# A change to a kernel

A Trainium2 kernel in raw Bass. Each change is traced through the code before it is run; then its result is given, and at the end why.

## The inputs

From the reference program:

~~~python
kernel_name = 'mk_adaln_attn_ffn_d1_seqx_r8_5a3939'
~~~

The reference program's inputs, by name, type and shape:

~~~text
x: float32 [32, 32, 512]
itok_B_0_30: int32 [32]
itok_B_0_7: int32 [32]
L0_cond_weights: float32 [32, 32, 32]
L0_attn_wq: float32 [512, 512]
L0_attn_wk: float32 [512, 512]
L0_attn_wv: float32 [512, 512]
L0_attn_wo: float32 [512, 512]
L0_cond2_W: float32 [512, 512]
L0_cond2_Wr: float32 [8, 512]
L0_cond2_A: float32 [8, 16, 512]
L0_cond2_B: float32 [8, 512, 16]
L0_ffn_up: float32 [16, 32, 128]
L0_ffn_down: float32 [16, 128, 32]
L0_ffn_perm: int32 [512]
~~~

## The kernel

This version passes the check below. Parts that the changes do not touch are left out, as marked.

~~~python
from contextlib import ExitStack
import numpy as np
import concourse.bass as bass
from concourse import mybir
F32 = mybir.dt.float32
F32R = mybir.dt.float32r
I32 = mybir.dt.int32
U32 = mybir.dt.uint32
BF16 = mybir.dt.bfloat16
ALU = mybir.AluOpType
ACT = mybir.ActivationFunctionType
AX_X = mybir.AxisListType.X
P = 128
B, T, D = 32, 32, 512
NH, HD = 32, 16
E, R = 8, 16
FH, FD, FM = 16, 32, 128
LANG_BIAS, SCALING = 5.0, 2.0
KC = D // P
TILES = B * T // P
BT = P // T
GT = 2
G = TILES // GT
N = GT * P
HC = P // HD
HG = HC // 2
XS = 2
# ... lines 28 to 55 left out
def build(nc, x, xT, who, wcond, wq, wk, wv, wo, w2b, wr, wa, up, down, perm, consts, cols, rows, out):
    ctx = ExitStack()
    with ctx:
        def sb(name, shape, dt=F32):
            return ctx.enter_context(nc.sbuf_tensor(name, shape, dt))
        def sem(name):
            return ctx.enter_context(nc.semaphore(name))
        WT = {n: sb(f"{n}T", [P, 2, KC, D], F32R) for n in ("wq", "wk", "wv", "wo", "w2")}
        aT = sb("aT", [P, 2, KC, P], F32R)
        rT = sb("rT", [P, KC, T])
        bT = sb("bT", [P, 2, D], F32R)
# ... lines 67 to 81 left out
        x1 = sb("x1", [P, 2, KC, N], F32R)
        xt = sb("xt", [P, 2, KC, N])
        hg = sb("hg", [P, 2, N], F32R)
        y = sb("y", [P, KC, N])
        x2 = sb("x2", [P, KC, N])
# ... lines 87 to 99 left out
        WB = D + P
        raw_w2b = [xt[:, 1, :, :].rearrange("p c n -> p (c n)")[:, 0:WB]] + [kbd1[:, WB * c:WB * c + WB]
                                                                            for c in range(KC - 1)]
        raw_a = rows_of(x2[:, 0:2, :].rearrange("p a n -> p (a n)"))
# ... lines 104 to 106 left out
        unperm, y2 = WT["wq"][:, 0, :, :], xc
# ... lines 108 to 113 left out
        def pbd_of(g, t, i):
            return kbd_pbd[i] if (g, t) == (G - 1, 1) else pbd[:, i, :, :, :]
        def pT(i):
            return pr[:, (i - 1) % 5, :, :]
# ... lines 118 to 143 left out
        full = {r: [sem(f"{r}{i}_full") for i in range(n)] for r, n in BANKS.items()}
        free = {r: [sem(f"{r}{i}_free") for i in range(n)] for r, n in BANKS.items()}
        def A(g, k):
            return "A", 8 * g + k
# ... lines 148 to 158 stand in the diff
                F_AT[name] = len(F_AT)
        f_fill(("w2", 0), ("w2", 1), ("w2", 2), ("b", 0), ("w2", 3))
        def f_ffn(g):
            f_fill((g, "LR"), (g, "LH"), (g, "W", 0), (g, "LT"), (g, "W", 1), (g, "GTR"))
            f_fill(*((g, "UP", r, j) for r in range(2) for j in range(4)))
        for _g in range(G):
            if _g:
                f_ffn(_g - 1)
            f_fill((_g, "WO", 0), (_g, "WO", 1))
        f_ffn(G - 1)
        f_fill((G - 1, "UN", 0), (G - 1, "UN", 1))
        def Fi(*name):
            return "F", F_AT[name]
        def vz_of(g, t):
            return vz[:, (GT * g + t) % 3, :, :]
        def prep(name, k=0):
            return Fi(name, k)
        def wait_rope(eng, g, i):
# ... lines 177 to 184 left out
        def bank(item):
            r, n = item
            return rings[r][n % BANKS[r]]
# ... lines 188 to 191 left out
        def wait_free(eng, item):
            r, n = item
            if n >= BANKS[r]:
                eng.wait_ge(free[r][n % BANKS[r]], n // BANKS[r])
        def wait_full(eng, item):
            r, n = item
            eng.wait_ge(full[r][n % BANKS[r]], n // BANKS[r] + 1)
        def wait_read(eng, item):
            r, n = item
            eng.wait_ge(free[r][n % BANKS[r]], n // BANKS[r] + 1)
# ... lines 202 to 213 left out
        def wait_pv(eng, n):
            tile, c = n // 4, n % 4
            if c == 3:
                wait_full(eng, PVi(tile // GT, tile % GT))
            else:
                eng.wait_ge(pv_done, 3 * tile + c + 1)
        def s_full(item):
            return full[item[0]][item[1] % BANKS[item[0]]]
        def s_free(item):
            return free[item[0]][item[1] % BANKS[item[0]]]
# ... lines 224 to 226 left out
        d_seq, d_rows = sem("d_seq"), sem("d_rows")
        d_wq2 = sem("d_wq2")
        d_xt = [sem(f"d_xt{g}") for g in range(G)]
        d_x1 = [sem(f"d_x1_{g}") for g in range(G)]
        d_up, d_dn, d_wgs, d_wg = sem("d_up"), sem("d_dn"), sem("d_wgs"), [sem(f"d_wg{t}") for t in range(GT)]
        w_hi, w_lo, wo_lo = sem("w_hi"), sem("w_lo"), sem("wo_lo")
        d_out = [sem(f"d_out{g}") for g in range(G)]
        idx_ready = sem("idx_ready")
        setup = sem("setup")
        wbd_ready = sem("wbd_ready")
# ... lines 237 to 243 stand in the diff
        kbd_v, kbd_p, scored = sem("kbd_v"), sem("kbd_p"), sem("scored")
        maxed, exped = sem("maxed"), sem("exped")
# ... lines 246 to 252 stand in the diff
        gap, gexp = sem("gap"), sem("gexp")
        hg_hi, hg_ready = sem("hg_hi"), sem("hg_ready")
        x_d = x.rearrange("(g t b) c d -> g (b c) t d", g=G, t=GT)
# ... lines 256 to 259 left out
        def _(sp):
# ... lines 261 to 308 left out
            for i in range(2):
                at = slice(2 * i, 2 * i + 2)
# ... lines 311 to 315 left out
        def _(pool):
# ... lines 317 to 334 left out
            def rope(g, i):
# ... lines 336 to 343 left out
            def k_blocks(g, t, c):
# ... lines 345 to 356 left out
            def kbd_zeros(t):
                wait_full(pool, S_scores(G - 1, 2 * t + 1))
                pool.memset(kbd[:, t, :, :, :], 0.0).then_inc(kbd_zero, 1)
            def wo_los():
                for h in range(2):
                    rows = slice(2 * h, 2 * h + 2)
# ... lines 363 to 377 stand in the diff
                pool.tensor_tensor(pr[:, i, :, :], pr[:, i, :, :],
                                   mx[:, i, :].unsqueeze(2).to_broadcast([P, NH // 2, T]),
                                   ALU.mult).then_inc(normed, 1)
# ... lines 381 to 389 left out
            for i in range(3):
                rope(0, i)
            for t in range(GT):
                for c in range(2):
                    k_blocks(0, t, c)
# ... lines 395 to 420 stand in the diff
                pe.matmul(dst, hi_l, hi_r, start=start, stop=False, skip_group_check=skip)
                pe.matmul(dst, hi_l, lo_r, start=False, stop=False, skip_group_check=skip)
                return pe.matmul(dst, lo_l, hi_r, start=False, stop=stop, skip_group_check=skip)
            def prep_w2(k):
                it = prep("w2", k)
                wait_free(pe, it)
                for c in range(KC):
                    last = pe.transpose(bank(it)[:, P * c:P * c + P], raw_w2b[c][:, P * k:P * k + P], ident)
                last.then_inc(s_full(it), 1)
            def prep_b():
                it = prep("b")
                wait_free(pe, it)
                for c in range(KC):
                    last = pe.transpose(bank(it)[:, P * c:P * c + P], raw_w2b[c][:, D:WB], ident)
                last.then_inc(s_full(it), 1)
            def cond(g, t):
# ... lines 437 to 442 left out
                for c in range(KC):
                    for r, it in enumerate(its):
                        rows = slice(P // 2 * r, P // 2 * r + P // 2)
                        at = P * c + P // 2 * t
                        last = pe.matmul(bank(it)[:, at:at + P // 2], xs[rows, g % XS, t, P * c:P * c + P],
# ... lines 448 to 450 left out
            def qk(g, name, first, i):
                W = WT[name]
# ... lines 453 to 457 left out
                for h in range(2):
                    c = 2 * i + h
                    for k in range(KC):
                        if g == 0 and c == 0 and k % 2 == 0:
                            wait_w(pe, name, k // 2 + 1)
                        last = mm3(bank(it)[:, N * h:N * h + N],
# ... lines 464 to 466 left out
            def v(g, t):
                it = A(g, V + t)
                wait_free(pe, it)
                W = WT["wv"]
                for k in range(KC):
                    last = mm3(bank(it)[:, :], xc[:, 0, k, P * t:P * t + P], xc[:, 1, k, P * t:P * t + P],
                               W[:, 0, k, :], W[:, 1, k, :], k == 0, k == KC - 1)
                last.then_inc(s_full(it), 1)
            def scores(g, t):
# ... lines 476 to 486 left out
                for c in range(KC):
                    wait_kbd(pe, g, t, c)
                    for b in range(BT):
                        at = P * t + T * b
                        for r in range(2):
                            rows = slice(P // 2 * r, P // 2 * r + P // 2)
                            last = pe.matmul(bank(its[r])[T * b:T * b + T, P * c:P * c + P],
                                             qr[rows, c, at:at + T], kbd[rows, t, c, b, :], start=False, stop=True,
                                             skip_group_check=True)
                            if c == KC - 1 and b == BT - 1:
                                last.then_inc(s_full(its[r]), 1)
                    if c < KC - 1:
                        last.then_inc(scored, 1)
            def pv(g, t, c):
                it = PVi(g, t)
                if c == 0:
# ... lines 503 to 511 stand in the diff
                                         vz_of(g, t)[:, 4 * c + j, HD * e:HD * e + 2 * HD],
                                         pbd_of(g, t, c // 2)[:, HC * (c % 2) + 2 * j + e, :, :],
                                         start=(e == 0), stop=(e == 1), skip_group_check=True)
                last.then_inc(pv_done if c < KC - 1 else s_full(it), 1)
            def wo_proj(g, i):
                it = Fi(g, "WO", i)
# ... lines 518 to 520 left out
                W, o = WT["wo"], attn
                for h in range(2):
                    c = 2 * i + h
                    for k in range(KC):
                        last = mm3(bank(it)[:, N * h:N * h + N],
# ... lines 526 to 547 stand in the diff
                wait_read(pe, Fi(g, "LR"))
                for t in range(GT):
                    last = pe.matmul(bank(it)[:, E * t:E * t + E], lg[:, P * t:P * t + P], con("pick"),
                                     start=True, stop=True)
                last.then_inc(s_full(it), 1)
            def turn_gates(g):
                it = Fi(g, "GTR")
                wait_free(pe, it)
                pe.wait_ge(gex_ready, g + 1)
                for t in range(GT):
# ... lines 558 to 569 stand in the diff
                it = Fi(g, "W", i)
                pe.wait_ge(hg_ready, g + 1)
                for h in range(2):
                    c = 2 * i + h
                    last = mm3(bank(it)[:, N * h:N * h + N], bT[:, 0, P * c:P * c + P], bT[:, 1, P * c:P * c + P],
                               hg[:, 0, :], hg[:, 1, :], False, h == 1, skip=True)
                last.then_inc(s_full(it), 1)
            def ffn_up(g, r):
                wait_read(pe, Fi(g, "W", r))
                for c in (2 * r, 2 * r + 1):
                    for j in range(4):
                        it = Fi(g, "UP", r, j)
                        if c % 2 == 0:
                            wait_free(pe, it)
                        at = slice(FD * j, FD * j + FD)
                        last = pe.matmul(bank(it)[:, N * (c % 2):N * (c % 2) + N], upw[at, c, :], x2[at, c, :],
                                         start=True, stop=True)
                        if c % 2:
                            last.then_inc(s_full(it), 1)
            def ffn_down(g, c):
                it = S_down(g, c // 2)
                if c % 2 == 0:
                    wait_free(pe, it)
                    for j in range(4):
                        wait_read(pe, Fi(g, "UP", c // 2, j))
                for j in range(4):
                    last = pe.matmul(bank(it)[32 * j:32 * j + 32, N * (c % 2):N * (c % 2) + N],
                                     dn[:, 4 * c + j, :], act[:, c // 2, j, c % 2, :],
# ... lines 598 to 617 stand in the diff
            qk(0, "wq", Q, 0)
            qk(0, "wq", Q, 1)
# ... lines 620 to 627 left out
            scores(0, 0)
            prep_w2(KC - 1)
# ... lines 630 to 651 stand in the diff
                        pv(g, 0, c)
                if g:
                    experts_lora(g - 1, 0)
                    experts_lora(g - 1, 1)
                if g == 0:
                    pv(0, 0, 0)
# ... lines 658 to 669 left out
                elif more:
# ... lines 671 to 675 left out
                    ffn_up(g - 1, 1)
                    pv(g, 0, 2)
                    pv(g, 0, 3)
                    v(g + 1, 0)
# ... lines 680 to 691 stand in the diff
                    pv(g, 1, 0)
                    pv(g, 1, 1)
                    ffn_down(g - 1, 0)
                    ffn_down(g - 1, 1)
                    pv(g, 1, 2)
                    pv(g, 1, 3)
                    ffn_down(g - 1, 2)
                    ffn_down(g - 1, 3)
# ... lines 700 to 707 stand in the diff
                    wait_w(pe, "a", 1)
# ... lines 709 to 732 stand in the diff
                return sc.activation(dst, src, ACT.Copy)
            def w_his(name, src, dst, landed):
                for h, got in enumerate(landed):
                    if got is not None:
                        sc.wait_ge(got, 16)
                    rows = slice(KC // len(landed) * h, KC // len(landed) * h + KC // len(landed))
                    copy(dst[:, 0, rows, :], src[:, rows, :]).then_inc(w_hi, 1)
            def blocks(g):
                sc.wait_ge(d_wgs, 16)
                for r in range(2):
                    wait_full(sc, A(g - 1, COND + r))
                for b in range(2):
                    i = sc.activation(wbd[:, :, b, :], wg[:, GT * g:GT * g + GT, :], ACT.Copy,
                                      scale=con("pair")[:, b:b + 1])
                i.then_inc(wbd_ready, 1)
# ... lines 748 to 754 left out
            def v_out(g, t):
# ... lines 756 to 763 left out
            def exp(g, i):
                wait_read(sc, S_scores(g, i))
                sc.activation(pr[:, i, :, :], pr[:, i, :, :], ACT.Exp, scale=float(HD) ** -0.5
                              ).then_inc(exped, 1)
            def gate_exp(g):
                sc.wait_ge(gap, g + 1)
                sc.activation(odds, odds, ACT.Exp).then_inc(gexp, 1)
            def gelu_table(g):
                sc.activation(unused[:, g:g + 1], con("pos"), ACT.Gelu)
            def h_out(g):
                it = Fi(g, "LH")
                wait_full(sc, it)
                copy(hs, bank(it)[:, 0:N]).then_inc(s_free(it), 1)
# ... lines 777 to 789 stand in the diff
            def split_hi(it, dst, s):
                wait_full(sc, it)
                copy(dst, bank(it)[:, :].rearrange("p (c n) -> p c n", n=dst.shape[-1])).then_inc(s, 1)
            def gelu(g, r):
                for j in range(4):
                    it = Fi(g, "UP", r, j)
                    wait_full(sc, it)
                    if g and j == 0:
# ... lines 798 to 809 stand in the diff
                if g:
                    sc.wait_ge(d_out[g - 1], 16 * KC)
                copy(y[:, 2 * i:2 * i + 2, :], bank(it)[:, :].rearrange("p (c n) -> p c n", n=N)
                     ).then_inc(s_free(it), 1)
# ... lines 814 to 819 stand in the diff
                split_hi(PVi(g, t), attn[:, 0, :, P * t:P * t + P], o_hi)
            def x1_out(g, i):
                wait_read(sc, Fi(g, "WO", i))
                copy(x1[:, 0, 2 * i:2 * i + 2, :], xt[:, g % 2, 2 * i:2 * i + 2, :]).then_inc(x1_hi, 1)
            sc.dma_start(ids[:, :, :], who).then_inc(d_ids, 16)
            sc.dma_start(permc[:, :], perm).then_inc(d_permc, 16)
# ... lines 826 to 837 left out
            exp(0, 0)
            v_out(0, 1)
            exp(0, 1)
            cond_hi(1, 0)
            cond_hi(1, 1)
# ... lines 843 to 887 stand in the diff
                    cond_hi(g + 2, 0)
                x1_out(g, 1)
                if g + 2 < G:
                    cond_hi(g + 2, 1)
# ... lines 892 to 902 stand in the diff
            def step(ins):
                steps[0] += 1
                ins.then_inc(setup, 1)
                ve.wait_ge(setup, steps[0])
            def split_lo(it, hi, lo, s_hi, n_hi):
                ve.wait_ge(s_hi, n_hi)
                src = bank(it)[:, 0:hi.free_size()]
                if len(hi.shape) == 3:
                    src = src.rearrange("p (c n) -> p c n", n=hi.shape[-1])
                wait_full(ve, it)
                ve.tensor_tensor(lo, src, hi.bitcast(F32), ALU.subtract).then_inc(s_free(it), 1)
            def w_los(name, src, dst, n, halves=(0, 1)):
                for h in halves[:n]:
                    rows = slice(KC // n * h, KC // n * h + KC // n)
                    ve.wait_ge(w_hi, W_AT[name] + h + 1)
                    ve.tensor_tensor(dst[:, 1, rows, :], src[:, rows, :], dst[:, 0, rows, :].bitcast(F32),
                                     ALU.subtract).then_inc(w_lo, 1)
            def w2_los(*ks):
                for k in ks:
                    split_lo(prep("w2", k), WT["w2"][:, 0, k, :], WT["w2"][:, 1, k, :], prep_hi,
                             k + 1 if k < KC - 1 else KC + 1)
# ... lines 924 to 934 left out
            def blocks(g):
                ve.wait_ge(d_wgs, 16)
                for r in range(2):
                    wait_full(ve, A(g - 1, COND + r))
                for b in range(2):
                    i = ve.tensor_scalar(wbd[:, :, b, :], wg[:, GT * g:GT * g + GT, :],
                                         con("pair")[:, b:b + 1], None, ALU.mult)
                i.then_inc(wbd_ready, 1)
            def rope(g, i):
# ... lines 944 to 952 left out
                half = HD // 2
# ... lines 954 to 967 left out
            def k_blocks(g, t, c):
# ... lines 969 to 980 left out
            def max_shift(g, i):
# ... lines 982 to 987 left out
                ve.tensor_tensor(pr[:, i, :, :], src, mx[:, i, :].unsqueeze(2).to_broadcast([P, NH // 2, T]),
                                 ALU.subtract).then_inc(s_free(it), 1)
            def sums(g, i):
                n = 4 * g + i
                ve.wait_ge(exped, n + 1)
                ve.tensor_reduce(sm[:, i, :], pr[:, i, :, :], AX_X, ALU.add).then_inc(summed, 1)
                ve.wait_ge(summed, n + 1)
                ve.reciprocal(mx[:, i, :], sm[:, i, :]).then_inc(recip, 1)
            def turn(g, i):
                ve.wait_ge(normed, 4 * g + i + 1)
# ... lines 998 to 1012 stand in the diff
                o = attn
                split_lo(PVi(g, t), o[:, 0, :, at], o[:, 1, :, at], o_hi, GT * g + t + 1)
            def add_x(g, i):
                it = Fi(g, "WO", i)
                half = xt[:, g % 2, 2 * i:2 * i + 2, :]
                wait_full(ve, it)
                ve.wait_ge(d_xt[g], 16)
                ve.tensor_tensor(half, bank(it)[:, :].rearrange("p (c n) -> p c n", n=N), half, ALU.add
                                 ).then_inc(s_free(it), 1)
            def x1_lo(g, i):
                at = slice(2 * i, 2 * i + 2)
                ve.wait_ge(x1_hi, 2 * g + i + 1)
                ve.tensor_tensor(x1[:, 1, at, :], xt[:, g % 2, at, :], x1[:, 0, at, :].bitcast(F32), ALU.subtract
                                 ).then_inc(x1_low, 1)
            def unpermuter():
                wait_full(ve, A(G - 1, Q + 1))
                ve.wait_ge(d_cols, 16)
# ... lines 1030 to 1037 stand in the diff
                wait_full(ve, it)
                ve.tensor_tensor(half, bank(it)[:, :].rearrange("p (c n) -> p c n", n=N), half, ALU.add
                                 ).then_inc(s_free(it), 1)
            def logits_out(g):
                it = Fi(g, "LR")
                wait_full(ve, it)
                ve.tensor_copy(lg, bank(it)[:, 0:N]).then_inc(s_free(it), 1)
# ... lines 1045 to 1066 left out
            def gates_out(g):
# ... lines 1068 to 1071 left out
                for t in range(GT):
                    last = ve.tensor_scalar(gex[:, t, :, :], top[:, t, :].unsqueeze(2).to_broadcast([P, E, R]),
                                            inverse[:, t:t + 1], SCALING, ALU.mult, ALU.mult)
                last.then_inc(gex_ready, 1)
            def gate_h(g):
# ... lines 1077 to 1123 left out
            w2_los(1)
            cond_lo(1, 0)
            turn(0, 0)
            cond_lo(1, 1)
            turn(0, 1)
# ... lines 1129 to 1192 stand in the diff
                    rope(g + 1, 3)
                    k_blocks(g + 1, 0, 0)
                    k_blocks(g + 1, 0, 2)
                    o_lo(g, 0)
                    k_blocks(g + 1, 1, 0)
# ... lines 1198 to 1221 stand in the diff
        "L0_cond2_Wr", "L0_cond2_A", "L0_ffn_up", "L0_ffn_down", "L0_ffn_perm"]
def laid_out(inputs):
    a = {n: np.asarray(inputs[n]) for n in inputs}
    a["xT"] = a["x"].reshape(G, N, KC, P).transpose(0, 3, 2, 1)
# ... lines 1226 to 1261 left out
~~~

## The check

Each version is built for the chip and then run in the instruction-level simulator with its race detector on. The run must end, and the outputs must be finite and agree with the reference within bounds. A version can fail by a data race, a semaphore race, a deadlock, NaN or inf, wrong values, a read of memory that it has not written, or a refusal by the build. The simulator fills memory that was never written with NaN and refuses most reads of bytes that still belong to an earlier tile.

## Change 1, to the kernel above

~~~diff
--- before.py
+++ after.py
@@ -148,11 +148,17 @@
         def S_at(g):
             return 8 * g - 2 if g else 0
         def S_scores(g, i):
+            if g == G - 1:
+                return ("A", 8 * G + i) if i < 2 else ("S", S_at(g) + i - 2)
             return "S", S_at(g) + i
         def PVi(g, t):
+            if g == G - 1:
+                return "A", 8 * G + 2 + t
             return "S", S_at(g) + 4 + (2 if g else 1) * t
         def S_down(g, h):
-            return "S", S_at(g + 1) + (5 + 2 * h if g + 1 < G else h)
+            if g + 1 < G - 1:
+                return "S", S_at(g + 1) + 5 + 2 * h
+            return "S", S_at(G - 1) + 2 * (g - (G - 2)) + 2 + h
         F_AT = {}
         def f_fill(*names):
             for name in names:
@@ -237,7 +243,8 @@
         vz_zero = sem("vz_zero")
         prep_hi = sem("prep_hi")
         rows_ready = sem("rows_ready")
-        d_cols, unperm_ready, y_hi = sem("d_cols"), sem("unperm_ready"), sem("y_hi")
+        d_cols, unperm_ready = sem("d_cols"), sem("unperm_ready")
+        y_hi, y_low = sem("y_hi"), sem("y_low")
         xc_hi = sem("xc_hi")
         rot_shuf, rot_sin, roped = sem("rot_shuf"), sem("rot_sin"), sem("roped")
         rot_v, roped_v = sem("rot_v"), sem("roped_v")
@@ -246,7 +253,7 @@
         mask_ready = sem("mask_ready")
         summed, recip, normed, turned = sem("summed"), sem("recip"), sem("normed"), sem("turned")
         pbd_zero, pbd_a, pv_done = sem("pbd_zero"), sem("pbd_a"), sem("pv_done")
-        pbd_v, kbd_zero = sem("pbd_v"), sem("kbd_zero")
+        pbd_v, pbd_p, kbd_zero = sem("pbd_v"), sem("pbd_p"), sem("kbd_zero")
         o_hi = sem("o_hi")
         x1_hi, x1_low = sem("x1_hi"), sem("x1_low")
         gstep, gex_ready = sem("gstep"), sem("gex_ready")
@@ -363,15 +370,25 @@
                     pool.wait_ge(w_hi, W_AT["wo"] + h + 1)
                     pool.tensor_tensor(WT["wo"][:, 1, rows, :], raw["wo"][:, rows, :],
                                        WT["wo"][:, 0, rows, :].bitcast(F32), ALU.subtract).then_inc(wo_lo, 1)
-            def add_rows(g):
-                pool.wait_ge(rows_ready, G - 1)
-                pool.wait_ge(d_x1[g], 16)
-                for c in range(KC):
+            def add_rows(g, *cs):
+                if cs[0] == 0:
+                    pool.wait_ge(rows_ready, G - 1)
+                    pool.wait_ge(d_x1[g], 16)
+                for c in cs:
                     wait_read(pool, S_down(g, c // 2))
                     pool.indirect_dma_start(out=out, out_offset=bass.IndirectOffsetOnAxis(
                                                 ap=row_at[:, g, c:c + 1], axis=0),
                                             in_=y[:, c, :], in_offset=None, compute_op=ALU.add
                                             ).then_inc(d_out[g], 16)
+            def probs_half(i):
+                pool.wait_ge(normed, 4 * G)
+                if i:
+                    pool.wait_ge(pbd_p, 2 * i)
+                pool.wait_ge(turned, 4 * (G - 1) + i + 3)
+                pool.wait_ge(kbd_zero, i + 1)
+                for b in range(2, BT):
+                    at = slice(T * b, T * b + T)
+                    pool.tensor_copy(pbd_of(G - 1, 1, i)[at, :, b, :], pT(2 + i)[at, :, :]).then_inc(pbd_p, 1)
             def norm(g, i):
                 n = 4 * g + i
                 pool.wait_ge(recip, n + 1)
@@ -395,26 +412,36 @@
             wait_w(pool, "wq")
             pool.memset(pbd[:, 0, :, :, :], 0.0).then_inc(pbd_zero, 1)
             for g in range(G):
-                if g == G - 1:
-                    kbd_zeros(0)
-                norm(g, 0)
-                norm(g, 1)
-                if g == G - 1:
-                    kbd_zeros(1)
+                more = g + 1 < G
+                if more:
+                    norm(g, 0)
+                    norm(g, 1)
                 if g == 0:
                     wo_los()
-                if g + 1 < G:
+                if more:
                     rope(g + 1, 0)
                 norm(g, 2)
                 norm(g, 3)
-                if g + 1 < G:
+                if more:
                     for i in range(1, 4):
                         rope(g + 1, i)
                     for t in range(GT):
                         k_blocks(g + 1, t, 1)
                         k_blocks(g + 1, t, 3)
-                if g:
-                    add_rows(g - 1)
+                else:
+                    probs_half(0)
+                    probs_half(1)
+                    add_rows(g - 1, 0, 1, 2, 3)
+                if g + 2 == G:
+                    add_rows(g - 1, 0, 1)
+                    kbd_zeros(0)
+                    add_rows(g - 1, 2)
+                    norm(G - 1, 0)
+                    norm(G - 1, 1)
+                    add_rows(g - 1, 3)
+                    kbd_zeros(1)
+                elif g and more:
+                    add_rows(g - 1, 0, 1, 2, 3)
         @block.tensor
         def _(pe):
             def mm3(dst, hi_l, lo_l, hi_r, lo_r, start, stop, skip=False):
@@ -503,9 +530,11 @@
                     wait_free(pe, it)
                     wait_read(pe, A(g, V + t))
                 n = 8 * g + 4 * t + c
-                pe.wait_ge(pbd_a, n // 2 + 1)
-                if g == G - 1:
-                    pe.wait_ge(pbd_v, 2 * t + c // 2 + 1)
+                if (g, t) == (G - 1, 1):
+                    pe.wait_ge(pbd_v, c // 2 + 1)
+                    pe.wait_ge(pbd_p, 2 * (c // 2) + 2)
+                else:
+                    pe.wait_ge(pbd_a, n // 2 + 1)
                 for e in range(2):
                     for j in range(4):
                         last = pe.matmul(bank(it)[32 * j:32 * j + 32, P * c:P * c + P],
@@ -526,22 +555,25 @@
                                    W[:, 0, k, P * c:P * c + P], W[:, 1, k, P * c:P * c + P],
                                    o[:, 0, k, :], o[:, 1, k, :], k == 0, k == KC - 1)
                 last.then_inc(s_full(it), 1)
-            def lora_down(g):
-                lr, lh = Fi(g, "LR"), Fi(g, "LH")
-                wait_free(pe, lr)
+            def router(g):
+                it = Fi(g, "LR")
+                wait_free(pe, it)
                 for i in range(2):
                     wait_read(pe, Fi(g, "WO", i))
                 for k in range(KC):
-                    last = pe.matmul(bank(lr)[T * k:T * k + T, 0:N], rT[:, k, :], xt[:, g % 2, k, :],
+                    last = pe.matmul(bank(it)[T * k:T * k + T, 0:N], rT[:, k, :], xt[:, g % 2, k, :],
                                      start=True, stop=True, skip_group_check=True)
-                last.then_inc(s_full(lr), 1)
-                wait_free(pe, lh)
-                for i in range(2):
-                    pe.wait_ge(x1_low, 2 * g + i + 1)
-                    for k in (2 * i, 2 * i + 1):
-                        last = mm3(bank(lh)[:, 0:N], aT[:, 0, k, :], aT[:, 1, k, :],
-                                   x1[:, 0, k, :], x1[:, 1, k, :], k == 0, k == KC - 1)
-                last.then_inc(s_full(lh), 1)
+                last.then_inc(s_full(it), 1)
+            def lora_down(g, i):
+                it = Fi(g, "LH")
+                if i == 0:
+                    wait_free(pe, it)
+                pe.wait_ge(x1_low, 2 * g + i + 1)
+                for k in (2 * i, 2 * i + 1):
+                    last = mm3(bank(it)[:, 0:N], aT[:, 0, k, :], aT[:, 1, k, :],
+                               x1[:, 0, k, :], x1[:, 1, k, :], k == 0, k == KC - 1)
+                if i == 1:
+                    last.then_inc(s_full(it), 1)
             def turn_logits(g):
                 it = Fi(g, "LT")
                 wait_free(pe, it)
@@ -558,12 +590,12 @@
                     last = pe.transpose(bank(it)[:, P * t:P * t + P],
                                         gex[:, t, :, :].rearrange("p e r -> p (e r)"), ident)
                 last.then_inc(s_full(it), 1)
-            def experts_base(g, c):
+            def experts_base(g, c, ks=range(KC)):
                 it = Fi(g, "W", c // 2)
-                if c % 2 == 0:
+                if c % 2 == 0 and ks[0] == 0:
                     wait_free(pe, it)
                 W, h = WT["w2"], c % 2
-                for k in range(KC):
+                for k in ks:
                     mm3(bank(it)[:, N * h:N * h + N], W[:, 0, k, P * c:P * c + P], W[:, 1, k, P * c:P * c + P],
                         x1[:, 0, k, :], x1[:, 1, k, :], h == 0 and k == 0, False, skip=True)
             def experts_lora(g, i):
@@ -598,20 +630,16 @@
                                      start=True, stop=True)
                 if c % 2:
                     last.then_inc(s_full(it), 1)
-            def unpermute(half, i):
+            def unpermute(c, part, i, first=False, last=False):
                 it = Fi(G - 1, "UN", i)
-                if half == 0:
+                if first:
                     wait_free(pe, it)
-                wait_read(pe, S_down(G - 1, half))
                 for h in range(2):
                     o = 2 * i + h
-                    for c in (2 * half, 2 * half + 1):
-                        for part in range(2):
-                            last = pe.matmul(bank(it)[:, N * h:N * h + N], unperm[:, c, P * o:P * o + P],
-                                             y2[:, part, c, :], start=(h == 0 and c == 0 and part == 0),
-                                             stop=(h == 1 and c == KC - 1 and part == 1), skip_group_check=True)
-                if half:
-                    last.then_inc(s_full(it), 1)
+                    ins = pe.matmul(bank(it)[:, N * h:N * h + N], unperm[:, c, P * o:P * o + P], y2[:, part, c, :],
+                                    start=first and h == 0, stop=last and h == 1, skip_group_check=True)
+                if last:
+                    ins.then_inc(s_full(it), 1)
             pe.wait_ge(d_cst, 16)
             cond(0, 0)
             cond(0, 1)
@@ -630,22 +658,28 @@
             v(0, 1)
             cond(1, 0)
             cond(1, 1)
+            scores(0, 1)
             for g in range(G):
                 more = g + 1 < G
                 if g:
-                    scores(g, 0)
-                    lora_down(g - 1)
-                    experts_base(g - 1, 0)
-                    turn_logits(g - 1)
-                scores(g, 1)
-                if g:
-                    for c in range(1, KC):
-                        experts_base(g - 1, c)
+                    router(g - 1)
+                    lora_down(g - 1, 0)
+                    lora_down(g - 1, 1)
+                    if more:
+                        experts_base(g - 1, 0)
+                        turn_logits(g - 1)
+                    else:
+                        turn_logits(g - 1)
+                        experts_base(g - 1, 0)
+                    experts_base(g - 1, 1)
+                    experts_base(g - 1, 2)
+                    if not more:
+                        turn_gates(g - 1)
+                    experts_base(g - 1, 3)
                 if more:
                     qk(g + 1, "wq", Q, 0)
-                if g:
-                    turn_gates(g - 1)
-                if more:
+                    if g:
+                        turn_gates(g - 1)
                     qk(g + 1, "wq", Q, 1)
                 else:
                     for c in range(KC):
@@ -680,12 +714,10 @@
                     ffn_down(g - 1, 0)
                     ffn_down(g - 1, 1)
                     v(g + 1, 1)
-                    pv(g, 1, 0)
-                    pv(g, 1, 1)
+                    for c in range(KC):
+                        pv(g, 1, c)
                     ffn_down(g - 1, 2)
                     ffn_down(g - 1, 3)
-                    pv(g, 1, 2)
-                    pv(g, 1, 3)
                 else:
                     ffn_up(g - 1, 0)
                     ffn_up(g - 1, 1)
@@ -700,8 +732,12 @@
                 if g + 2 < G:
                     cond(g + 2, 0)
                     cond(g + 2, 1)
+                if more:
+                    scores(g + 1, 0)
                 wo_proj(g, 0)
                 wo_proj(g, 1)
+                if more:
+                    scores(g + 1, 1)
                 if g == 0:
                     wait_read(pe, prep("w2", KC - 1))
                     wait_read(pe, prep("b"))
@@ -709,24 +745,44 @@
                     pe.wait_ge(d_w["r"], 16)
                     pe.wait_ge(d_up, 16)
                     pe.wait_ge(d_dn, 16)
-            lora_down(G - 1)
-            experts_base(G - 1, 0)
+            low, high = (0, 1), (2, 3)
+            lora_down(G - 1, 0)
+            router(G - 1)
+            experts_base(G - 1, 0, low)
+            experts_base(G - 1, 1, low)
             turn_logits(G - 1)
-            for c in range(1, KC):
-                experts_base(G - 1, c)
+            lora_down(G - 1, 1)
+            experts_base(G - 1, 0, high)
+            experts_base(G - 1, 1, high)
             turn_gates(G - 1)
+            experts_base(G - 1, 2)
             experts_lora(G - 1, 0)
+            experts_base(G - 1, 3)
+            ffn_up(G - 1, 0)
             experts_lora(G - 1, 1)
-            ffn_up(G - 1, 0)
             ffn_up(G - 1, 1)
             ffn_down(G - 1, 0)
             ffn_down(G - 1, 1)
             ffn_down(G - 1, 2)
             ffn_down(G - 1, 3)
             pe.wait_ge(unperm_ready, KC)
-            for half in range(2):
-                for i in range(2):
-                    unpermute(half, i)
+            pe.wait_ge(y_hi, 1)
+            for i in range(2):
+                unpermute(0, 0, i, first=True)
+                unpermute(1, 0, i)
+            wait_read(pe, S_down(G - 1, 0))
+            for i in range(2):
+                unpermute(0, 1, i)
+                unpermute(1, 1, i)
+            for i in range(2):
+                pe.wait_ge(y_hi, 2)
+                unpermute(2, 0, i)
+                pe.wait_ge(y_hi, 3)
+                unpermute(3, 0, i)
+                pe.wait_ge(y_low, 1)
+                unpermute(2, 1, i)
+                pe.wait_ge(y_low, 2)
+                unpermute(3, 1, i, last=True)
         @block.scalar
         def _(sc):
             def copy(dst, src):
@@ -777,13 +833,11 @@
             def probs_block(g, t, i):
                 n = 4 * g + 2 * t + i
                 sc.wait_ge(turned, n + 1)
-                if (g, t) == (G - 1, 1):
-                    sc.wait_ge(kbd_zero, i + 1)
-                elif n >= 2:
+                if n >= 2:
                     wait_pv(sc, 2 * (n - 2) + 1)
                 else:
                     sc.wait_ge(pbd_zero, 2)
-                for b in range(BT if g < G - 1 else 2):
+                for b in range(BT):
                     at = slice(T * b, T * b + T)
                     last = copy(pbd_of(g, t, i)[at, :, b, :], pT(2 * t + i)[at, :, :])
                 last.then_inc(pbd_a, 1)
@@ -798,12 +852,11 @@
                         wait_full(sc, S_down(g - 1, r))
                     sc.activation(act[:, r, j, :, :], bank(it)[:, :].rearrange("p (h n) -> p h n", h=2), ACT.Gelu
                                   ).then_inc(s_free(it), 1)
-            def x2_out(g):
-                for i in range(2):
-                    it = Fi(g, "W", i)
-                    wait_full(sc, it)
-                    copy(x2[:, 2 * i:2 * i + 2, :], bank(it)[:, :].rearrange("p (c n) -> p c n", n=N)
-                         ).then_inc(s_free(it), 1)
+            def x2_out(g, i):
+                it = Fi(g, "W", i)
+                wait_full(sc, it)
+                copy(x2[:, 2 * i:2 * i + 2, :], bank(it)[:, :].rearrange("p (c n) -> p c n", n=N)
+                     ).then_inc(s_free(it), 1)
             def y_out(g, i):
                 it = S_down(g, i)
                 wait_full(sc, it)
@@ -814,6 +867,10 @@
             def y_his(i):
                 wait_full(sc, Fi(G - 1, "WO", 1))
                 split_hi(S_down(G - 1, i), y2[:, 0, 2 * i:2 * i + 2, :], y_hi)
+            def y_hi_chunk(c):
+                it = S_down(G - 1, c // 2)
+                wait_full(sc, it)
+                copy(y2[:, 0, c, :], bank(it)[:, N * (c % 2):N * (c % 2) + N]).then_inc(y_hi, 1)
             def o_out(g, t):
                 if g + 1 < G:
                     wait_full(sc, A(g + 1, V + t))
@@ -843,45 +900,56 @@
             w_his("a", raw_a, aT, (d_w["a"],))
             for g in range(G):
                 more = g + 1 < G
-                if g:
-                    exp(g, 0)
+                if g == 0:
+                    probs_block(0, 0, 0)
+                    probs_block(0, 0, 1)
+                    exp(0, 2)
+                    exp(0, 3)
+                    probs_block(0, 1, 0)
+                    v_out(1, 0)
+                    o_out(0, 0)
+                    probs_block(0, 1, 1)
+                    v_out(1, 1)
+                    o_out(0, 1)
+                elif more:
                     h_out(g - 1)
-                    exp(g, 1)
+                    exp(g, 2)
                     gate_exp(g - 1)
-                if g in (0, G - 1):
+                    exp(g, 3)
+                    gelu_table(g - 1)
                     probs_block(g, 0, 0)
+                    x2_out(g - 1, 0)
+                    x2_out(g - 1, 1)
+                    gelu(g - 1, 0)
                     probs_block(g, 0, 1)
-                exp(g, 2)
-                exp(g, 3)
-                if not more:
+                    gelu(g - 1, 1)
+                    probs_block(g, 1, 0)
+                    v_out(g + 1, 0)
                     o_out(g, 0)
-                if g:
+                    y_out(g - 1, 0)
+                    probs_block(g, 1, 1)
+                    v_out(g + 1, 1)
+                    o_out(g, 1)
+                    y_out(g - 1, 1)
+                else:
+                    probs_block(g, 0, 0)
+                    h_out(g - 1)
+                    gate_exp(g - 1)
+                    probs_block(g, 0, 1)
+                    exp(g, 2)
+                    exp(g, 3)
                     gelu_table(g - 1)
-                    x2_out(g - 1)
-                if not more:
+                    o_out(g, 0)
+                    x2_out(g - 1, 0)
+                    x2_out(g - 1, 1)
                     gelu(g - 1, 0)
-                    probs_block(g, 1, 0)
-                    probs_block(g, 1, 1)
                     gelu(g - 1, 1)
                     o_out(g, 1)
                     y_out(g - 1, 0)
                     y_out(g - 1, 1)
-                else:
-                    if g:
-                        probs_block(g, 0, 0)
-                        gelu(g - 1, 0)
-                        probs_block(g, 0, 1)
-                        gelu(g - 1, 1)
-                    probs_block(g, 1, 0)
-                    v_out(g + 1, 0)
-                    o_out(g, 0)
-                    if g:
-                        y_out(g - 1, 0)
-                    probs_block(g, 1, 1)
-                    v_out(g + 1, 1)
-                    if g:
-                        y_out(g - 1, 1)
-                    o_out(g, 1)
+                if more:
+                    exp(g + 1, 0)
+                    exp(g + 1, 1)
                 x1_out(g, 0)
                 if g + 2 < G:
                     wait_full(sc, Fi(g, "WO", 1))
@@ -892,11 +960,12 @@
             h_out(G - 1)
             gate_exp(G - 1)
             gelu_table(G - 1)
-            x2_out(G - 1)
+            x2_out(G - 1, 0)
             gelu(G - 1, 0)
             gelu(G - 1, 1)
             y_his(0)
-            y_his(1)
+            for c in (2, 3):
+                y_hi_chunk(c)
         @block.vector
         def _(ve):
             steps = [0]
@@ -998,15 +1067,12 @@
                 if i:
                     ve.wait_ge(turned, 4 * g + i)
                 ve.transpose(pT(i), pr[:, i, :, :]).then_inc(turned, 1)
-            def probs_half(t, i):
-                ve.wait_ge(turned, 4 * (G - 1) + 2 * t + i + 1)
-                if t:
-                    ve.wait_ge(kbd_zero, i + 1)
-                else:
-                    wait_pv(ve, 8 * (G - 1) + 2 * i - 3)
-                for b in range(2, BT):
+            def probs_half(i):
+                ve.wait_ge(turned, 4 * (G - 1) + i + 3)
+                ve.wait_ge(kbd_zero, i + 1)
+                for b in range(2):
                     at = slice(T * b, T * b + T)
-                    last = ve.tensor_copy(pbd_of(G - 1, t, i)[at, :, b, :], pT(2 * t + i)[at, :, :])
+                    last = ve.tensor_copy(pbd_of(G - 1, 1, i)[at, :, b, :], pT(2 + i)[at, :, :])
                 last.then_inc(pbd_v, 1)
             def o_lo(g, t):
                 at = slice(P * t, P * t + P)
@@ -1030,8 +1096,19 @@
                 for c in range(KC):
                     ve.tensor_scalar(unperm[:, c, :], col_no, permf[:, c:c + 1], None, ALU.is_equal
                                      ).then_inc(unperm_ready, 1)
-            def y_lo(i):
-                split_lo(S_down(G - 1, i), y2[:, 0, 2 * i:2 * i + 2, :], y2[:, 1, 2 * i:2 * i + 2, :], y_hi, i + 1)
+            def y_lo_half():
+                split_lo(S_down(G - 1, 0), y2[:, 0, 0:2, :], y2[:, 1, 0:2, :], y_hi, 1)
+            def y_lo_chunk(c):
+                it = S_down(G - 1, c // 2)
+                ve.wait_ge(y_hi, c)
+                wait_full(ve, it)
+                ve.tensor_tensor(y2[:, 1, c, :], bank(it)[:, N * (c % 2):N * (c % 2) + N],
+                                 y2[:, 0, c, :].bitcast(F32), ALU.subtract).then_inc(y_low, 1)
+            def x2_second():
+                it = Fi(G - 1, "W", 1)
+                wait_full(ve, it)
+                ve.tensor_copy(x2[:, 2:4, :], bank(it)[:, :].rearrange("p (c n) -> p c n", n=N)
+                               ).then_inc(s_free(it), 1)
             def add_ffn(i):
                 it = Fi(G - 1, "UN", i)
                 half = xt[:, (G - 1) % 2, 2 * i:2 * i + 2, :]
@@ -1129,64 +1206,37 @@
             for g in range(G):
                 more = g + 1 < G
                 if g and not more:
-                    max_shift(g, 0)
-                    max_shift(g, 1)
                     logits_out(g - 1)
-                    sums(g, 0)
-                    sums(g, 1)
+                    turn(g, 1)
                     gates_top(g - 1)
-                    turn(g, 0)
-                    turn(g, 1)
                     max_shift(g, 2)
                     gates_out(g - 1)
-                    probs_half(0, 0)
-                    probs_half(0, 1)
                     max_shift(g, 3)
                     gate_h(g - 1)
                     sums(g, 2)
                     sums(g, 3)
+                    turn(g, 2)
+                    probs_half(0)
+                    turn(g, 3)
+                    probs_half(1)
                     o_lo(g, 0)
+                    o_lo(g, 1)
                 elif g:
-                    max_shift(g, 0)
-                    max_shift(g, 1)
                     logits_out(g - 1)
+                    max_shift(g, 2)
                     gates_top(g - 1)
-                    max_shift(g, 2)
+                    max_shift(g, 3)
                     gates_out(g - 1)
-                    max_shift(g, 3)
-                    sums(g, 0)
-                    gate_h(g - 1)
                     sums(g, 1)
-                    rope(g + 1, 0)
                     turn(g, 0)
                     turn(g, 1)
+                    gate_h(g - 1)
+                    rope(g + 1, 0)
                     sums(g, 2)
                     sums(g, 3)
                     rope(g + 1, 1)
-                else:
-                    w2_los(2)
-                    max_shift(0, 2)
-                    max_shift(0, 3)
-                    split_lo(prep("b"), bT[:, 0, :], bT[:, 1, :], prep_hi, KC)
-                    rope(1, 0)
-                    sums(0, 2)
-                    sums(0, 3)
-                    w2_los(3)
-                    rope(1, 1)
-                turn(g, 2)
-                turn(g, 3)
-                if g == 0:
-                    rope(1, 2)
-                    blocks(2)
-                    rope(1, 3)
-                    o_lo(0, 0)
-                    k_blocks(1, 0, 0)
-                    k_blocks(1, 0, 2)
-                    o_lo(0, 1)
-                    k_blocks(1, 1, 0)
-                    k_blocks(1, 1, 2)
-                    w_los("a", raw_a, aT, 1)
-                elif more:
+                    turn(g, 2)
+                    turn(g, 3)
                     if g + 2 < G:
                         blocks(g + 2)
                     rope(g + 1, 2)
@@ -1198,24 +1248,55 @@
                     k_blocks(g + 1, 1, 2)
                     o_lo(g, 1)
                 else:
-                    probs_half(1, 0)
-                    probs_half(1, 1)
-                    o_lo(g, 1)
+                    w2_los(2)
+                    max_shift(0, 2)
+                    max_shift(0, 3)
+                    split_lo(prep("b"), bT[:, 0, :], bT[:, 1, :], prep_hi, KC)
+                    rope(1, 0)
+                    sums(0, 2)
+                    sums(0, 3)
+                    w2_los(3)
+                    rope(1, 1)
+                    turn(g, 2)
+                    turn(g, 3)
+                    rope(1, 2)
+                    blocks(2)
+                    rope(1, 3)
+                    o_lo(0, 0)
+                    k_blocks(1, 0, 0)
+                    k_blocks(1, 0, 2)
+                    o_lo(0, 1)
+                    k_blocks(1, 1, 0)
+                    k_blocks(1, 1, 2)
+                if more:
+                    max_shift(g + 1, 0)
+                    max_shift(g + 1, 1)
+                if g == 0:
+                    w_los("a", raw_a, aT, 1)
                 add_x(g, 0)
+                if more:
+                    sums(g + 1, 0)
                 x1_lo(g, 0)
+                if g + 2 == G:
+                    sums(G - 1, 1)
                 add_x(g, 1)
                 if g + 2 < G:
                     cond_lo(g + 2, 0)
+                if g + 2 == G:
+                    turn(G - 1, 0)
+                if g + 1 == G:
+                    logits_out(g)
                 x1_lo(g, 1)
                 if g + 2 < G:
                     cond_lo(g + 2, 1)
-            logits_out(G - 1)
             gates_top(G - 1)
             gates_out(G - 1)
             gate_h(G - 1)
             unpermuter()
-            y_lo(0)
-            y_lo(1)
+            x2_second()
+            y_lo_half()
+            y_lo_chunk(2)
+            y_lo_chunk(3)
             add_ffn(0)
             add_ffn(1)
 _INS = ["x", "xT", "ids", "L0_cond_weights", "L0_attn_wq", "L0_attn_wk", "L0_attn_wv", "L0_attn_wo", "w2b",
~~~

### Trace

1. The diff, hunk by hunk:
 - `S_scores`, `PVi` and `S_down`: last-group scores 0 and 1 and both last PV items move to ring A; S indices are renumbered.
 - Semaphores `y_low` and `pbd_p` are new.
 - Pool: `add_rows` is split by chunk, `probs_half` is new, and norms and `kbd_zeros` move.
 - PE `pv` waits: `pbd_v` and `pbd_p` for tile (G-1,1), `pbd_a` otherwise.
 - PE: `lora_down` is split into `router` and `lora_down(g, i)`; `experts_base` takes `ks`; `unpermute` goes by chunk.
 - PE order: scores of g+1 surround `wo_proj(g)`; the tail is reordered around ring F.
 - Scalar: `probs_block` copies all BT blocks, `x2_out` goes per half, `y_hi_chunk` is new, the loop is reordered.
 - Vector: `probs_half(i)` takes b=0,1; `y_lo_chunk` and `x2_second` are new; the loop is reordered.

2. Ring S and A numbers, with G=4 and N=256. `S_at(3)`=22. Scores(3,0..1) are A 32,33; scores(3,2..3) are S 22,23; down(2) is S 24,25; down(3) is S 26,27; PV(3,0..1) are A 34,35. Down(1) is 14+5=19 and 21, with PV(2) at 18 and 20. Does a number repeat or leave a gap? S 18,19,20,21,22,...,27 is dense. The offsets Q, V and COND are in left-out lines, so the last number A used before 32 cannot be read directly. V followed by COND on PE suggests that 31 is V+1. No printed line contradicts this.

3. Scores moved earlier. PE issues `scores(3,0)` after `v(3,1)`, then WO(2), then `scores(3,1)`. Vector runs `o_lo(g,1)`, then `max_shift(g+1,0)`, `max_shift(g+1,1)` and `add_x(g,0)`. S 8 and 9 (group 1, t=1) need earlier S banks read by `o_lo(0,·)` or `max_shift(1,·)`, none of which needs scores(1,1). No cycle forms here.

4. Probability counts. `sums` must run in order n: `sums(3,0)` and `sums(3,1)` run at g=2, and 2 and 3 at g=3. Pool runs norm(3,0) and norm(3,1) at g=2, after `add_rows(1,2)`, which needs `y_out(1,1)`. Scalar issues that before exp(3,0). Vector `turn(3,0)` needs normed 13, and its sums precede it. Normed reaches 16 after norm(3,3), meeting `pool.wait_ge(normed, 4 * G)`.

5. `pbd_p`: Pool increments it twice per i, and i=1 first waits for 2. PE waits for 2 when c<2 and 4 when c≥2. `pbd_v` reaches 1 and then 2. `turned` is awaited at 15 and 16, the values that turn(3,2) and turn(3,3) produce. Both halves wait for `kbd_zero`, so the four diagonal blocks have writers ordered after the zeros. The counts agree.

6. `y_out(2,0)` waits for `d_out[1]` at 64. `add_rows(1,3)` stands in Pool's g=2 trip, after norm(3,1), whose sums come before anything that needs `y_out(2,0)`. That wait can be met.

7. Ring F. The numbering is untouched: with LR = n, `f_ffn` gives LH n+1, W0 n+2, LT n+3, W1 n+4, GTR n+5, UP(0,0..3) n+6..n+9. How many banks has F? `BANKS` is left out, but it can be bounded. In the passing code `turn_gates` precedes every `experts_lora`, and W0 becomes full only in `experts_lora(·,0)`, behind `hg_ready`. With 3 banks GTR would reuse unread W0 and hang. With 2 banks W1 would reuse unread W0 and hang too. With 1 bank LT would need W0 read. So F has at least 4.

8. The upper bound. `cond` works on two A items at once (`for r, it in enumerate(its)`), and `scores` likewise holds two S items, so A and S need at least 2 each. Items carry `N * h:N * h + N` with h=1, which is 512 fp32, a whole 2 KiB bank. The Trainium skill's PSUM page gives 8 such banks per partition. Hence F is exactly 4, with A=2 and S=2.

9. The new PE tail, partly: `experts_lora(G - 1, 0)`, `experts_base(G - 1, 3)`, `ffn_up(G - 1, 0)`, `experts_lora(G - 1, 1)`. Earlier parts first. `lora_down(3,0)` takes LH, whose bank was used by UP(2,1,3) at n-3, and `router` takes LR from UP(2,1,2) at n-4; gelu reads both. W0 (n+2) reuses WO0 at n-2, read by `add_x`. LT reuses WO1, W1 reuses LR and GTR reuses LH. All have readers not dependent on later PE work.

10. `ffn_up(3,0)`: `wait_read(pe, Fi(g, "W", 0))` is met by `x2_out(3,0)`. For c=0, `wait_free(pe, it)` runs for each j:
 - j=0: n+6 reuses n+2 = W0, already read.
 - j=1: n+7 reuses n+3 = LT, read by the gate path before `hg_ready`.
 - j=2: n+8 reuses n+4 = W1. `eng.wait_ge(free[r][n % BANKS[r]], n // BANKS[r])` demands that W1 has been read.

11. Who reads W1? Only `x2_second`, which does `wait_full(ve, it)` before its increment of `s_free(it)`. Who fills W1? `experts_base` gives no increment; only `last.then_inc(s_full(it), 1)` in `experts_lora(3,1)` does. PE issues that after `ffn_up(3,0)` in the same stream. PE waits for Vector's read, Vector waits for W1 full, and W1 full stands behind PE's wait. Could another increment satisfy it? Each item of the ring gives one free, so the count stays one short. The old tail issued both `experts_lora` calls before `ffn_up`, and the g≤2 trips still do. The cycle is closed at the tail alone.

12. Remaining places, briefly. The split `experts_base` over `low` and `high` starts the bank once, at h=0 and k=0. The c=1 columns then find clear bits and overwrite, so the sums hold. In `unpermute`, start is on c=0, part 0, h=0 and stop is on the last matmul. The chunk waits `y_hi` 2,3 and `y_low` 1,2 match one increment each after `y_his(0)`. `y_hi_chunk` overwrites `attn` space after `y_his` has waited for WO(3,1).

13. Weighing. No race or uninitialised read appears in the printed lines before the tail. The wait in `ffn_up(3,0)` at j=2 cannot be met on any schedule, given four F banks; a count of five would hang at j=3 by the same arithmetic. The forecast is a deadlock in the last group's feed-forward part.

Verdict before the run: it deadlocks (chance of passing: 4 in 100).

### Result

The version failed with a data race.

~~~text
RaceCondition: Serialization hazard (Pool instruction with Q7 core 4 reading SBUF partitions 64-79 then Pool instruction with Q7 core 0 reading SBUF partitions 64-79): the earlier instruction completes at semaphore $150 >= 64 and engine Pool has only waited for $150 >= 0 when the current instruction issues; two Q7 cores both reading, or both writing, the same 16 SBUF partitions at the same time can corrupt data and hang the Pool engine (seen on trn2 hardware). Make the Pool engine wait for the earlier instruction's completion before it issues the current one.
Earlier instruction:
I-329 :  PL DMACopy out=[dt.float32@out_0_set:[[256, 2048], [1, 256]]] in=[dt.float32@y_set+768:[[1024, 128], [1, 256]], dt.uint32@row_at_set+7:[[16, 128], [1, 1]], R[Pool_last_index_327]] queue=qPoolDynamic mode=Copy oob_is_err=True cce_op=AluOpType.add single_packet=False ant_dge_precooked=False  update:S[d_out1]+=16
Current instruction:
I-339 :  PL TensorCopy wait:S[kbd_zero]>=1 out=[dt.float32@kbd_set+262208:[[4096, 32], [128, 16], [1, 32]]] in=[dt.float32@pr_set+164352:[[2560, 32], [1, 512]]]  update:S[pbd_p]++1
~~~

## Trying a fix

I-329 is `add_rows(1, 3)` (`row_at` offset 7, `d_out[1]` reaching 64), where core 4 reads partitions 64-79. The change puts Pool's `probs_half` behind it. I-339 is the b=2 copy of `probs_half(0)`; it starts at partition 64, so core 0 serves 64-79. Pool never waits for `d_out[1]`. The new copy brought the fault, so its helper must wait for 64. Mirrored slip: `add_rows(2, ...)` follows the copies before Pool waits for `pbd_p` 4. `probs_half(0)` also waits for `kbd_zero` 1, although the memset of `kbd_zeros(1)` ends at 2; its wait for `normed` at 16 already covers that memset, since `norm(3, 3)` comes after it on Pool, so a wait for 2 only states that order. Behind the race stands the deadlock of steps 10 and 11: `ffn_up(G - 1, 0)` needs W1 read before `experts_lora(G - 1, 1)` fills it. That call must go first.

~~~diff
--- before.py
+++ after.py
@@ -383,8 +383,9 @@
             def probs_half(i):
                 pool.wait_ge(normed, 4 * G)
+                pool.wait_ge(d_out[G - 3], 16 * KC)
                 if i:
                     pool.wait_ge(pbd_p, 2 * i)
                 pool.wait_ge(turned, 4 * (G - 1) + i + 3)
-                pool.wait_ge(kbd_zero, i + 1)
+                pool.wait_ge(kbd_zero, GT)
                 for b in range(2, BT):
                     at = slice(T * b, T * b + T)
@@ -432,4 +433,5 @@
                     probs_half(0)
                     probs_half(1)
+                    pool.wait_ge(pbd_p, 2 * GT)
                     add_rows(g - 1, 0, 1, 2, 3)
                 if g + 2 == G:
@@ -759,6 +761,6 @@
             experts_lora(G - 1, 0)
             experts_base(G - 1, 3)
+            experts_lora(G - 1, 1)
             ffn_up(G - 1, 0)
-            experts_lora(G - 1, 1)
             ffn_up(G - 1, 1)
             ffn_down(G - 1, 0)
~~~

Each new Pool wait counts only earlier Pool work: four DMAs give 64, two memsets give 2, four copies give 4. None depends on later Pool work, so no cycle arises, and both changes of core mapping are fenced. With `experts_lora` first, `x2_second` can read W1 before the third UP bank is claimed. The remaining risk is a fault in the reordered tail or in left-out lines that the early stop hid; a pass is likelier than not. Chance of passing: 77 in 100.

The patched version failed with a data race.

~~~text
PsumBankConflict: PSUM bank conflict (core 0): DVE READ(ps_S1) and the earlier Activation READ(ps_S1) both use PSUM bank 3, partitions 0-31, and nothing orders them: the earlier instruction is Activation instruction #182 and engine DVE is only synchronized with Activation instructions through #181. Two engines may not access one 2048-byte PSUM bank within the same 32-partition quadrant at the same time, reads included and whether or not their bytes overlap (here partitions 0-127 on Activation and 0-127 on DVE): the bank is one single-ported RAM per partition and the hardware does not arbitrate. On trn2 the NEFF runs to completion and NRT reports TRAINIUM_NC_ERROR_TYPE_PSUM_COLLISION (NRT_EXEC_COMPLETED_WITH_ERR, code 1004), a colliding read can return corrupted data and a colliding Activation or DVE write is mostly dropped; measured for every pairing of a PE write, an Activation read or write and a DVE read or write in one block, clean across quadrants and across banks. Order the two with a semaphore wait, or put them on different banks. (neuron-cc's scheduler fences such pairs, in a
~~~

### A second try, on top of the first

The first race is gone, and no deadlock is reported; a fault that the early stop hid now shows. The message, cut at its end, names unordered Activation and DVE reads of `ps_S1`. `S_down(3, 1)` is S 27, the odd bank of two, and holds chunks 2 and 3. `y_his(0)` raises `y_hi` to 1, `y_hi_chunk(2)` to 2 and `y_hi_chunk(3)` to 3. The change's `ve.wait_ge(y_hi, c)` lets `y_lo_chunk(2)` start at 2, while Activation may be reading the same bank for chunk 3. That fits DVE being synchronized through #181 but not #182. Chunk 3 already waits for 3. Both subtractions must wait until Activation has left the bank, so the wait must be for 3, `KC - 1`. `y_lo_half` reads the other S bank and needs nothing.

~~~diff
--- before.py
+++ after.py
@@ -1103,5 +1103,5 @@
             def y_lo_chunk(c):
                 it = S_down(G - 1, c // 2)
-                ve.wait_ge(y_hi, c)
+                ve.wait_ge(y_hi, KC - 1)
                 wait_full(ve, it)
                 ve.tensor_tensor(y2[:, 1, c, :], bank(it)[:, N * (c % 2):N * (c % 2) + N],
~~~

Activation's last read of the bank gives the third `y_hi` increment, so both Vector reads follow it. `y_hi_chunk(3)` waits only for the full bank, not for Vector, so no cycle forms, and PE's `y_low` counts stay 1 and 2. PE had filled the bank before either engine read it. What can still fail is the unpermute end or a value check that the stop hid; that weighs little, since the fault lay in the last group's output. Chance of passing: 88 in 100.

The patched version passed the check.

The run confirms that waiting for 3 orders both subtractions after Activation's last read of `ps_S1`; the patched version was not run on a chip. It cures the fault and gives up the overlap of `y_lo_chunk(2)` with `y_hi_chunk(3)`. "the wait must be for 3" is too strong: the message also allows different banks. The `pbd_p`, `kbd_zero` and `experts_lora` edits were never tested alone. The first try's "Mirrored slip" was no fault: `add_rows(2, ...)` waits for `y_out(2, 0)`, which Activation issues after `o_out(3, 1)`; that needs PE's `pv(3, 1, 3)`, which waits for `pbd_p` at 4. The added wait for `pbd_p` in front of it repeats an order that the code already had. The raised wait for `kbd_zero` repeats one too: the wait for `normed` at 16 already covers the memset of `kbd_zeros(1)`.

## Why change 1 failed

The rule that decides the first race is the one that the message shows: a Pool compute instruction counts its cores from its start partition. Before the change Vector made these copies, so the printed lines held no such pair on Pool.

On a chip, the hazard of two cores on the same partitions is real on trn2, but whether this pair meets there is unclear. Each core works through Pool instructions in turn, by the Trainium skill's GPSIMD page, and `normed` at 16 comes from norms issued after the DMA. That may already order the index reads, though the checker does not count it.

The second fault has its own rule, in the Trainium skill's PSUM page: two engines may not access one bank within the same 32-partition quadrant at once, two reads included. A count that guards only the bytes of `y2` is therefore too low. Before the change each half of y went through `split_lo`, behind a single `y_hi` increment for the whole bank, so the two engines read it one after the other.

The trace in hindsight. Step 5 went wrong. It checked `pbd_p`, `pbd_v`, `turned` and `kbd_zero`, then closed with "The counts agree". It never looked at Pool's own neighbours or at the start partition of `pool.tensor_copy(pbd_of(G - 1, 1, i)[at, :, b, :], ...)`. With `range(2, BT)` the starts are 64 and 96. Step 13 rests on this gap.

Step 12 matched the `y_hi` waits of the chunks to their increments, but did not ask which bank Activation still reads at a count of 2. The increments were right and the bank was still shared.

The hang of steps 7 to 11 recounts correctly, given four F banks. The first run stopped before it, and the first try moved `experts_lora(G - 1, 1)` ahead in the same patch that cured the race. No run therefore shows the hang itself, and it remains a likely fault that the code supports.

To carry over. When an instruction that does not start at partition 0 moves to Pool, map its cores from its start partition. Then check that it and each Pool instruction near it, indirect DMAs included, that reads or writes the same partitions as it does under a different core map are ordered: the later one must issue after the earlier one has completed, by Pool's own wait or an explicit drain, or by a chain of waits through other engines. When a PSUM read is split into chunks and another engine uses the same bank and quadrant, count the waits by bank and quadrant as well as by bytes.
